# A change to a kernel

A Trainium2 kernel in raw Bass. Each change is traced through the code before it is run; then its result is given, and at the end why.

## The inputs

The reference program's inputs, by name, type and shape:

~~~text
x: float32 [8, 256, 320]
ctx_2048: float32 [8, 256, 512]
fside_S_0: float32 [256]
L0_xattn_Wq: float32 [320, 320]
L0_xattn_Wk: float32 [320, 512]
L0_xattn_Wv: float32 [320, 512]
L0_xattn_Wk_ip: float32 [320, 512]
L0_xattn_Wv_ip: float32 [320, 512]
L0_xattn_Wo: float32 [320, 320]
L0_xattn_bo: float32 [320]
L1_xattn_W_q: float32 [320, 320]
L1_xattn_W_k: float32 [512, 320]
L1_xattn_W_v: float32 [512, 320]
L1_xattn_W_k_ip: float32 [512, 320]
L1_xattn_W_v_ip: float32 [512, 320]
L1_xattn_W_out: float32 [320, 320]
L1_xattn_b_out: float32 [320]
~~~

## The kernel

This version passes the check below. Parts that the changes do not touch are left out, as marked.

~~~python
from contextlib import ExitStack
import numpy as np
import concourse.bass as bass
from concourse import mybir
F32 = mybir.dt.float32
F32R = mybir.dt.float32r
ALU = mybir.AluOpType
ACT = mybir.ActivationFunctionType
AX = mybir.AxisListType.X
B, S, C, E, H, D = 8, 256, 320, 512, 20, 16
U = 2 * B
TXT0 = 77
TXT1 = 252
NIP = 4
KEPT = 2
KC = 3
EC = 4
NG = 5
NP = H // 2
KROWS = 48
QROWS = 52
IROWS = 16
PR = 3
HR = 2
VS = 22
VW = H * VS + 10
CHUNK = (128, 128, 64)
PARTS = ((0, 1), (2,))
HALVES = (slice(0, 2), slice(2, 4))
JOBS = (("Qa", "Qb", "Kt", "Ka", "Kb", "KT", "V0", "V1", "V2"),
        ("Qa", "Qb", "Ka", "Kb", "V1", "V2", "G0", "G1"))
LOWS = (("Qa", "Qb", "Ka", "Kb", "KT"), ("Qa", "Qb", "Ka", "Kb", "G0", "G1"))
SIZE = {"Qa": 16, "Qb": 5, "Kt": 12, "KT": 3, "Ka": 24, "Kb": 8, "V0": 12, "V1": 12, "V2": 12, "G0": 4, "G1": 8}
PACE = ((13, 13, 12, 12, 11, 10, 10, 9, 8, 6), (12, 11, 11, 11, 10, 9, 9, 6, 5, 5))
FIRST = (14, 14, 14, 14, 9, 3, 2, 2, 2, 30)
LATE_MAX = ((0, 0), (1, 0))
PAIRS = (2, 1, 2, 1, 2, 1, 1, 0, 0, 0)
PAIRS_FIRST = (2, 1, 2, 1, 1, 1, 1, 1, 0, 0)
SHIFT = 7
IP_AT = ((1, 0), (1, 2))
def lay(u):
    return u // B
def job_no(u, job):
    before = 9 * u if u <= B else 9 * B + 8 * (u - B)
    return before + JOBS[lay(u)].index(job) + 1
def low_no(u, job):
    before = 5 * u if u <= B else 5 * B + 6 * (u - B)
    return before + LOWS[lay(u)].index(job) + 1
def norm_parts(u):
    return {g: (4 * g, 4 * g + 4) for g in range(NG)} if u == U - 1 else {3: (0, 16), 4: (16, H)}
def norms_no(u, g):
    return 2 * (u - B) + list(norm_parts(u)).index(g) + 1
def folded(u):
    return B <= u < U - 2
def closing_no(u):
    return u - (U - 2) + 1
def thirds(n):
    return n // 3, n // 3, n - 2 * (n // 3)
def plan(u, j):
    L, q = lay(u) if u >= 0 else 0, u * NP + j
    pace = () if u + 2 >= U else FIRST if u < 0 else PACE[lay(u + 2)]
    pieces = []
    if pace:
        before = sum(pace[:j])
        for n in thirds(pace[j]):
            ends = 0
            done = []
            for job in JOBS[lay(u + 2)]:
# ... lines 69 to 137 left out
    return out
def high_columns(m):
    return slice(128 * m, 128 * m + CHUNK[m])
def low_columns(m):
    return slice(C, C + 64) if m == 2 else slice(C + 64 + 128 * m, C + 192 + 128 * m)
LOW_PIECES = ((slice(0, 256), slice(C + 64, 2 * C)), (slice(256, C), slice(C, C + 64)))
class Once:
    def __init__(self, engine):
        self.engine, self.met = engine, {}
    def wait_ge(self, sem, value):
        if value > self.met.get(id(sem), 0):
            self.met[id(sem)] = value
            self.engine.wait_ge(sem, value)
def build(nc, xT, cT, cipT, fs, Wq0, Wk0, Wv0, Wki0, Wvi0, Wo0, bo0,
          Wq1, Wk1, Wv1, Wki1, Wvi1, Wo1, bo1, ident_d, ind_d, hm_d, outT):
    with ExitStack() as ctx:
        def sb(name, shape, dt=F32):
            return ctx.enter_context(nc.sbuf_tensor(name, shape, dt))
        def ps(name):
            return ctx.enter_context(nc.psum_tensor(name, [128, 512], F32))
        def sem(name):
            return ctx.enter_context(nc.semaphore(name))
# ... lines 160 to 162 left out
        cc = sb("cc", [128, EC, 2, S], F32R)
        chi, clo = (cc[:, :, i, :] for i in range(2))
        wq = sb("wq", [128, KC, 2 * C], F32R)
        wo = sb("wo", [128, KC, 2 * C], F32R)
        wki = sb("wki", [128, EC, 2 * C], F32R)
# ... lines 168 to 175 left out
        QP = [sb(f"QP{i}", [128, NP, 2, S], F32R) for i in range(2)]
        KP = [sb(f"KP{i}", [128, NP, S], F32R) for i in range(2)]
        qhi = sb("qhi", [128, KC, S], F32R)
        qlo = sb("qlo", [128, KC, S], F32R)
        khi = sb("khi", [128, KC, S], F32R)
        klo = sb("klo", [128, KC, S], F32R)
        VX_all = sb("VX", [128, 3 * VW])
        VX = [VX_all[:, VW * i:VW * i + VW] for i in range(3)]
        TI = VX_all[:, 0:4 * C].rearrange("p (r c n) -> p r c n", r=2, c=2)
        VY = [sb(f"VY{i}", [128, 2, VW]) for i in range(3)]
        VXh = [v[:, 0:H * VS].rearrange("p (h r) -> p h r", r=VS) for v in VX]
        VYh = [v[:, :, 0:H * VS].rearrange("p c (h r) -> p c h r", r=VS) for v in VY]
        P = sb("P", [128, PR, 2, 2, S])
        Y = sb("Y", [128, PR, 2, 2, S])
# ... lines 190 to 195 left out
        G = [flat(wkv)[:, 896 * i:896 * i + 896] for i in range(3)]
        PH = [flat(wkv)[:, 2688 + 1024 * i:2688 + 1024 * i + 1024].rearrange("p (c a s) -> p c a s", c=2, a=2) for i in range(HR)]
        Vs = [sb(f"Vs{i}", [128, 512]) for i in range(2)]
        O2 = sb("O2", [128, 2, 2, C])
        O = [O2[:, i] for i in range(2)]
# ... lines 201 to 209 left out
        ST = sb("ST", [128, 2, H, 6])
        ones = ST[:, :, :, :].rearrange("p c h r -> p (c h r)")[:, 0:128]
        gap = sb("gap", [128, S])
# ... lines 213 to 220 left out
        VB = VB_all[:, :].rearrange("p (n c) -> p n c", c=C)
# ... lines 222 to 236 left out
        def stage(flat_tile, at, n):
            return flat_tile[:, at:at + n * C].rearrange("p (k n) -> p k n", n=C)
# ... lines 239 to 247 left out
        qd = [[nc.dram_tensor(f"q{p}d{u}", shape, F32, kind="Internal").ap()
               for p, shape in enumerate(((2, 3, 128, S), (1, 3, 64, S)))] for u in range(U)]
        kd = [[nc.dram_tensor(f"k{p}d{u}", shape, F32, kind="Internal").ap()
               for p, shape in enumerate(((2, 3, 128, S), (1, 3, 64, S)))] for u in range(U)]
        cd = [nc.dram_tensor(f"cd{b}", (128, EC * 2 * S), F32, kind="Internal").ap() for b in range(B)]
        vipd = nc.dram_tensor("vipd", (B, NIP * C), F32, kind="Internal").ap()
        x1d = nc.dram_tensor("x1d", (C, B * S), F32, kind="Internal").ap()
        pe_mx, pe_sc, pe_gp, pe_pv, pe_bg = (sem(f"pe_{n}") for n in ("mx", "sc", "gp", "pv", "bg"))
        pe_nt, pe_sr, pe_ot, pe_wt, pe_op, pe_mb, pe_ip = (
            sem(f"pe_{n}") for n in ("nt", "sr", "ot", "wt", "op", "mb", "ip"))
        ac_x, ac_c, ac_exp, ac_ph, ac_bg, ac_vs, ac_sr, ac_ot, ac_wt, ac_ex, ac_mb, ac_w, ac_set, ac_ip = (
            sem(f"ac_{n}") for n in ("x", "c", "exp", "ph", "bg", "vs", "sr", "ot", "wt", "ex", "mb", "w", "set", "ip"))
        dv_q, dv_mx, dv_bg, dv_fix, dv_y, dv_nb, dv_o, dv_n2, dv_st, dv_sr, dv_ot, dv_op, dv_bd, dv_add, dv_f, dv_wt, dv_set, dv_ip, dv_vg, dv_ic = (
            sem(f"dv_{n}") for n in ("q", "mx", "bg", "fix", "y", "nb", "o", "n2", "st", "sr", "ot", "op", "bd", "add", "f", "wt", "set", "ip", "vg", "ic"))
        po_y, po_rn, po_ip, po_set, po_v, po_q, po_mix = (sem(f"po_{n}") for n in ("y", "rn", "ip", "set", "v", "q", "mix"))
        lo_x, lo_c = sem("lo_x"), sem("lo_c")
        lo_w = {n: sem(f"lo_w_{n}") for n in ("q0", "k0", "ki0", "v0", "vi0", "o0", "q1", "k1", "v1", "o1")}
# ... lines 265 to 268 left out
        l_q, l_k = sem("l_q"), sem("l_k")
# ... lines 270 to 273 left out
        def ind_ready(u):
            u = u if u < 2 else B + u % 2 if u >= B else u % 2
            return l_ind[u], 32
        def rows_landed(u):
            return l_m[u % 2], 64 * (u // 2 + 1) if u < B else 256 + 32 + 64 * ((u - B) // 2 + 1)
        def half(a, rows):
            return slice(64 * a, 64 * a + rows)
        def pack_landed(u, m):
            return l_ld[u % 2][m], 64 * (u // 2 + 1)
        def split_context(u):
            return u < B + KEPT
        def context_ready(u):
            return (lo_c, 4 * (u + 1)) if split_context(u) else (l_cc, 16 * (u - B - KEPT + 1))
        held = {}
        left = {}
        bank_of = {}
        def projected(u, job):
            return bank_of["bg", u, job]
        def tensor_program(_):
# ... lines 293 to 296 left out
            def freed(what):
# ... lines 298 to 300 left out
                elif kind == "bg":
                    pe.wait_ge(ac_bg, job_no(a, what[2]))
                    if what[2] in LOWS[lay(a)]:
                        pe.wait_ge(dv_bg, low_no(a, what[2]))
                    if lay(a) and what[2] in ("V1", "V2"):
                        pe.wait_ge(dv_vg, 2 * (a - B) + 1 + (what[2] == "V2"))
                elif kind == "sc":
                    pe.wait_ge(ac_exp, 2 * a + what[2] + 1)
# ... lines 309 to 326 left out
                elif kind == "ip":
                    pe.wait_ge(*((ac_ip, 1), (ac_ip, 2), (dv_ip, 1), (dv_ip, 2), (dv_ip, 2), (ac_ip, 5))[a])
            def take(*what):
                bank = min((b for b in pool if id(b) not in held), key=lambda b: at.get(id(b), 0))
                if id(bank) in left:
                    freed(left[id(bank)])
                left[id(bank)] = what
                held[id(bank)] = True
                bank_of[what] = bank
                return bank
            def give(bank, behind=0):
                clock[0] += 1
                at[id(bank)] = clock[0] + behind
                del held[id(bank)]
            def chain(out, pairs, signal=None, done=None):
                for n, (l, r) in enumerate(pairs):
                    rows = out[0:l.shape[1]] if len(l.shape) == 2 else out
                    made = mm(rows, l, r, start=(n == 0), stop=(n == len(pairs) - 1))
                    if n == len(pairs) - 1:
                        if signal is not None:
                            made.then_inc(signal, 1)
                        if done is not None:
                            give(done)
                    yield
            def pairs320(W, m, hi, lo):
                hs, ls = high_columns(m), low_columns(m)
                out = []
                for k in range(2):
                    out += [(W[:, k, hs], hi[:, k, 0:S]), (W[:, k, hs], lo[:, k, 0:S]), (W[:, k, ls], hi[:, k, 0:S])]
                return out + [(W[:, 2, hs], hi[:, 2, 0:S]), (W[:, 2, ls], hi[:, 2, 0:S])]
            def both(W, k):
                return W[:, k, 2 * 128:2 * 128 + 128]
            def stacked320(W, hi, lo):
                out = []
                for k in range(2):
                    out += [(both(W, k), hi[:, k, 0:S]), (W[:, k, high_columns(2)], lo[:, k, 0:S])]
                return out + [(both(W, 2), hi[:, 2, 0:S])]
            def stacked512(W, ts):
                out = []
                for k in range(EC):
                    pair = [(both(W, k), chi[:, k, ts]), (W[:, k, high_columns(2)], clo[:, k, ts])]
                    out += pair if k < EC - 1 else pair[::-1]
                return out
            def keys512(W, m, ts):
                hs, ls = high_columns(m), low_columns(m)
                out = []
                for k in range(EC):
                    out += [(W[:, k, hs], chi[:, k, ts]), (W[:, k, hs], clo[:, k, ts]), (W[:, k, ls], chi[:, k, ts])]
                return out
            def pairs512(W, ms, ts):
                out = []
                for k in range(EC):
                    out += [(W[:, 0, k, ms], chi[:, k, ts]), (W[:, 0, k, ms], clo[:, k, ts]), (W[:, 1, k, ms], chi[:, k, ts])]
                return out
            def gram(bank, ch):
                ts, wide = slice(128 * ch, 128 * ch + 128), 384 + 128 * ch
                steps = []
                for k in range(EC):
                    whole = [(slice(0, wide), chi[:, k, ts], cc[:, k, :, :].rearrange("p z s -> p (z s)")[:, 0:wide])]
                    cross = [(slice(S, S + 128), clo[:, k, ts], chi[:, k, 0:128])] if ch else []
                    steps += whole + cross if k == 0 else cross + whole
                for n, (cols, l, r) in enumerate(steps):
                    made = mm(bank[:, cols], l, r, start=(n == 0), stop=(n == len(steps) - 1))
                    if n == len(steps) - 1:
                        made.then_inc(pe_bg, 1)
                        give(bank)
                    yield
            def prepare(u):
                L = lay(u)
                for part, chunks in enumerate(PARTS):
                    bank = take("bg", u, "Qa" if part == 0 else "Qb")
                    pe.wait_ge(lo_w[f"q{L}"], 1)
                    pe.wait_ge(lo_x, 3 * (u + 1))
                    if part == 1:
                        yield from chain(bank[:, 0:S], stacked320(wq, khi, klo), pe_bg, bank)
                    else:
                        for n, m in enumerate(chunks):
                            yield from chain(bank[:, n * S:n * S + S], pairs320(wq, m, khi, klo),
                                             *((pe_bg, bank) if m == chunks[-1] else ()))
                if L == 0:
                    bank = take("bg", u, "Kt")
                    pe.wait_ge(lo_w["k0"], 1)
                    pe.wait_ge(*context_ready(u))
                    for n, _ in enumerate(chain(bank[:, 0:C], [(c, w) for w, c in pairs512(wk, slice(0, C), slice(0, 128))], pe_bg, bank)):
                        yield
                        if n == 5:
                            pe.wait_ge(lo_w["k0"], 2)
                for part, chunks in enumerate(PARTS):
                    bank = take("bg", u, "Ka" if part == 0 else "Kb")
                    pe.wait_ge(*((lo_w["k1"], 2) if L else (lo_w["ki0"], 2)))
                    pe.wait_ge(*context_ready(u))
                    lo = 0 if L else TXT0 - 1
                    if part == 1:
                        yield from chain(bank[:, lo:S], stacked512(wki, slice(lo, S)), pe_bg, bank)
                    else:
                        for n, m in enumerate(chunks):
                            yield from chain(bank[:, n * S + lo:n * S + S], keys512(wki, m, slice(lo, S)),
                                             *((pe_bg, bank) if m == chunks[-1] else ()))
                if L == 0:
                    bank = take("bg", u, "KT")
                    pe.wait_ge(ac_bg, job_no(u, "Kt"))
                    pe.wait_ge(l_w["ident"], 16)
                    for m in range(KC):
                        made = nc.tensor.transpose(bank[0:CHUNK[m], 78 * m:78 * m + TXT0],
                                                   kt[0:TXT0, 128 * m:128 * m + CHUNK[m]], ident[0:TXT0, 0:TXT0])
                        if m == KC - 1:
                            made.then_inc(pe_bg, 1)
                            give(bank)
                        yield
                for job, ch, w in (("V0", 0, wv), ("V1", 0, wvi), ("V2", 1, wvi))[L:]:
                    bank = take("bg", u, job)
                    if L:
                        pe.wait_ge(lo_w["v1"], 2)
                        pe.wait_ge(dv_ic, u - B + 1)
                    else:
                        pe.wait_ge(lo_w["v0" if job == "V0" else "vi0"], 1)
                    ts = slice(128 * ch, 128 * ch + 128)
                    n = C + NIP * L
                    yield from chain(bank[:, 0:n], [(c, v) for v, c in pairs512(w, slice(0, n), ts)], pe_bg, bank)
                for ch in range(2 * L):
                    bank = take("bg", u, f"G{ch}")
                    yield from gram(bank, ch)
# ... lines 449 to 462 left out
            def shift_rows(u):
                R = 2 * H if lay(u) == 0 else H
                bank = take("sr", u)
                pe.wait_ge(dv_mx, (u + 1) * H)
                pe.wait_ge(l_w["ident"], 16)
                for sc in range(2):
                    made = nc.tensor.transpose(bank[0:R, sc * 128:sc * 128 + 128], m_sb[:, sc, 0:R], ident[:, :])
                made.then_inc(pe_sr, 1)
                give(bank)
# ... lines 472 to 492 left out
            def quad(q, dst):
# ... lines 494 to 497 left out
                pe.wait_ge(ac_ph, 2 * k + 2)
                pe.wait_ge(ac_bg, job_no(u, "G1"))
                pe.wait_ge(dv_bg, low_no(u, "G1"))
                jobs = ((0, 0), (512, 0), (256, 1), (640, 1)) if dst == 0 else ((128, 0), (384, 1), (768, 1))
                for n, (col, src) in enumerate(jobs):
# ... lines 503 to 505 left out
            def weigh(u, g):
                L, i = lay(u), u % 3
                last = u * NP + 2 * g + 1
                pe.wait_ge(ac_exp, 2 * last + 2)
                pe.wait_ge(ac_bg, job_no(u, "V2"))
                pe.wait_ge(dv_set, 2)
                if L == 0:
# ... lines 513 to 536 left out
            def values_back(u, g):
                k, nt = (u * NG + g) % 2, 4 if lay(u) == 0 else 2
                bank = take("nt", u * NG + g)
                pe.wait_ge(ac_vs, u * NG + g + 1)
                for t in range(nt):
                    made = nc.tensor.transpose(bank[:, 128 * t:128 * t + 128], Vs[k][:, 128 * t:128 * t + 128], ident[:, :])
                made.then_inc(pe_nt, 1)
                give(bank)
# ... lines 545 to 560 left out
            def image_weights_back(u):
                bank = take("wt", u)
                pe.wait_ge(dv_wt, u - B + 1)
                for sc in range(2):
                    made = nc.tensor.transpose(bank[0:H * NIP, sc * 128:sc * 128 + 128],
                                               w4[:, sc, :, :].rearrange("p h n -> p (h n)"), ident[:, :])
                made.then_inc(pe_wt, 1)
                give(bank)
            def output(u, part):
                L = lay(u)
                bank = take("op", u, part)
                pe.wait_ge(lo_w[f"o{L}"], 1)
                pe.wait_ge(ac_ot, 2 * u + 2)
                pe.wait_ge(dv_ot, 2 * u + 2)
# ... lines 575 to 582 left out
                for n, m in enumerate(PARTS[part]):
                    M = CHUNK[m]
# ... lines 585 to 591 left out
            def last_output(u):
                for m in range(KC):
                    bank = take("op", u, m)
                    pe.wait_ge(ac_ot, 2 * u + 2)
                    pe.wait_ge(dv_ot, 2 * u + 2)
                    for k, (l, r) in enumerate(pairs320(wo, m, ahi, alo)):
                        mm(bank[0:CHUNK[m], 0:S], l, r, start=(k == 0), stop=False)
            def last_image(u):
                pe.wait_ge(ac_wt, closing_no(u))
                pe.wait_ge(ac_mb, closing_no(u))
                for m in range(KC):
                    mm(bank_of["op", u, m][0:CHUNK[m], 0:S], Mb[:, m * 128:m * 128 + CHUNK[m]], wT[:, :],
                       start=False, stop=True).then_inc(pe_op, 1)
# ... lines 605 to 617 left out
            def image_tokens(part):
                if part == 0:
# ... lines 620 to 629 left out
                    pe.wait_ge(dv_set, 3)
                    mm(bank[:, 0:128], ones, cs[:, 128:256], start=True, stop=True).then_inc(pe_ip, 1)
                    give(bank)
                else:
                    pe.wait_ge(dv_set, 4)
                    for i in range(2):
                        bank = take("ip", 3 + i)
                        pe.wait_ge(ac_ip, i + 1)
                        for m in range(KC):
                            M = CHUNK[m]
# ... lines 640 to 642 left out
                    bank = take("ip", 5)
                    mm(bank[0:B * NIP, 0:C], stack, parts[1], start=True, stop=True).then_inc(pe_ip, 1)
                    give(bank)
            def repeat(n):
                bank = take("idle", n)
                for _ in range(n):
                    mm(bank[:, :], wki[:, 0, 0:128], wki[:, 1:3, 0:256], start=True, stop=True)
                give(bank)
# ... lines 651 to 693 left out
        def two(bank, M, n):
            return bank[0:M, 0:n * S].rearrange("p (c s) -> p c s", s=S)
        def job_parts(job):
            chunks = PARTS[0 if job[1] == "a" else 1]
            return CHUNK[chunks[0]], slice(chunks[0], chunks[-1] + 1), len(chunks)
        def store(engine, dma, u, job, part, planes, dram, signal):
            for tile, zs, lows in planes:
                engine.wait_ge(ac_bg, job_no(u, job))
                if lows:
                    engine.wait_ge(dv_bg, low_no(u, job))
                if part == 0:
                    for z in range(3)[zs]:
                        dma(dram[0][:, z].rearrange("m p s -> p m s"), tile[:, 0:2, :].bitcast(F32)).then_inc(signal, 16)
                else:
                    n = len(range(3)[zs])
                    dma(dram[1][0, zs].rearrange("z p s -> p z s"),
                        tile[0:64, 2, None, :].to_broadcast([64, n, S]).bitcast(F32)).then_inc(signal, 16)
        def store_queries(engine, dma, u, part):
            store(engine, dma, u, "Qb" if part else "Qa", part, ((qhi, slice(0, 3, 2), 0), (qlo, slice(1, 2), 1)), qd[u], l_q)
        def store_keys(engine, dma, u, part):
            job = "KT" if lay(u) == 0 else "Kb" if part else "Ka"
            store(engine, dma, u, job, part, ((khi, slice(0, 2), 0), (klo, slice(2, 3), 1)), kd[u], l_k)
        def head_rows(dram, m):
            chunk = dram[m // 2][m % 2]
            return chunk.rearrange("z (d j a) s -> (z d) j a s", a=2, d=D)
        def load_queries(engine, dma, u, m):
            i, js = u % 2, slice(4 * m, min(4 * m + 4, NP))
            engine.wait_ge(l_q, 80 * (u + 1))
            engine.wait_ge(po_set, 2 + i)
            if u >= 2:
                engine.wait_ge(pe_sc, 2 * ((u - 2) * NP + js.stop))
            for a in range(2):
                dma(QP[i][half(a, KROWS), js, a, :].bitcast(F32), head_rows(qd[u], m)[:, :, a, :]).then_inc(l_ld[i][m], 16)
        def load_keys(engine, dma, u, m):
            i, js = u % 2, slice(4 * m, min(4 * m + 4, NP))
            engine.wait_ge(l_k, 80 * (u + 1))
            if u >= 2:
                engine.wait_ge(pe_sc, 2 * ((u - 2) * NP + js.stop))
            for a in range(2):
                dma(KP[i][half(a, KROWS), js, :].bitcast(F32), head_rows(kd[u], m)[:, :, a, :]).then_inc(l_ld[i][m], 16)
# ... lines 734 to 746 left out
        def scalar_program(_):
            ac = Once(nc.scalar)
            act = nc.scalar.activation
            def copy(out, src):
                return act(out, src, ACT.Copy)
            def split_x(u):
                ac.wait_ge(l_x, 32 * (u + 1))
                ac.wait_ge(l_k, 80 * u)
                if u:
                    ac.wait_ge(pe_bg, job_no(u - 1, "Qb"))
                for k in range(KC):
                    copy(khi[0:CHUNK[k], k, :], xin[0:CHUNK[k], k, :]).then_inc(ac_x, 1)
            def split_c(u):
                ac.wait_ge(l_c, 16 * (u + 1))
                if u:
                    ac.wait_ge(pe_bg, job_no(u - 1, JOBS[lay(u - 1)][-1]))
                ac.wait_ge(l_cs, 16 * (min(u, B) - KEPT))
                for k in range(EC):
                    copy(chi[:, k, :], c_sb[:, k, :]).then_inc(ac_c, 1)
            def split_w(W, src, landed, ks=slice(None)):
                ac.wait_ge(*landed)
                copy(W[:, ks, 0:C] if W in (wq, wo, wki) else W[:, 0, ks, 0:C], src).then_inc(ac_w, 1)
            def projection(u, job):
                L, b, i = lay(u), u % B, u % 3
                bank = projected(u, job)
                ac.wait_ge(pe_bg, job_no(u, job))
                if job[0] == "Q":
                    M, cs, n = job_parts(job)
                    ac.wait_ge(l_q, 80 * u)
                    copy(qhi[0:M, cs, :], two(bank, M, n)).then_inc(ac_bg, 1)
                elif job == "Kt":
                    if u:
                        ac.wait_ge(pe_bg, job_no(u - 1, "KT"))
                    copy(kt[0:TXT0, :], bank[0:TXT0, 0:C]).then_inc(ac_bg, 1)
                elif job == "KT":
                    ac.wait_ge(l_k, 80 * u)
                    copy(khi[:, 0:2, 0:TXT0], bank[:, 0:156].rearrange("p (c t) -> p c t", c=2)[:, :, 0:TXT0])
                    copy(khi[0:64, 2, 0:TXT0], bank[0:64, 156:156 + TXT0]).then_inc(ac_bg, 1)
                elif job[0] == "K":
                    M, cs, n = job_parts(job)
                    src = two(bank, M, n)
                    ac.wait_ge(l_k, 80 * u)
                    if L == 0:
                        copy(khi[0:M, cs, TXT0:S], src[:, :, TXT0:S]).then_inc(ac_bg, 1)
                    else:
                        ac.wait_ge(dv_ip, 2)
                        copy(khi[0:M, cs, TXT1:S], kip[0:M, 0, cs, NIP * b:NIP * b + NIP].bitcast(F32))
                        copy(klo[0:M, cs, TXT1:S], kip[0:M, 1, cs, NIP * b:NIP * b + NIP].bitcast(F32))
                        copy(khi[0:M, cs, 0:TXT1], src[:, :, 0:TXT1]).then_inc(ac_bg, 1)
                elif job[0] == "V":
                    src = bank[:, 0:C].rearrange("p (h d) -> p h d", d=D)
                    ac.wait_ge(dv_set, 2)
                    ac.wait_ge(pe_pv, NG * (u - 2))
                    if job == "V0":
                        copy(VXh[i][0:TXT0, :, 0:D], src[0:TXT0]).then_inc(ac_bg, 1)
                    elif job == "V1" and L == 0:
                        copy(VYh[i][64:128, 0, :, 0:D], src[64:128]).then_inc(ac_bg, 1)
                    else:
                        copy(VYh[i][:, int(job[1]) - 1, :, 0:D], src).then_inc(ac_bg, 1)
                else:
                    ch = int(job[1])
                    ac.wait_ge(pe_gp, 2 * NP * (u - B - 2))
                    ac.wait_ge(pe_bg, job_no(B - 1, "V2"))
                    copy(G[i][:, 256 * ch:256 * ch + 256], bank[:, 0:S]).then_inc(ac_bg, 1)
            def shift_rows(u):
                R = 2 * H if lay(u) == 0 else H
                ac.wait_ge(pe_sr, u + 1)
                if u:
                    ac.wait_ge(*rows_landed(u - 1))
                copy(mhi[0:R, :], bank_of["sr", u][0:R, 0:S]).then_inc(ac_sr, 1)
                if u < B:
                    rows_out(ac, nc.scalar.dma_start, u, (mhi,))
            def split(tile, n, halves):
                return tile[:, :, n, :] if halves else tile[:, n, :, :]
            def scored(q, n):
                return bank_of["sc", q, n][:, :].rearrange("p (x s) -> p x s", s=S)
            def rounded_weights(q, halves):
                k = q - B * NP
                for n in range(2):
                    ac.wait_ge(pe_sc, 2 * q + n + 1)
                    ac.wait_ge(pe_gp, 2 * (k - HR) + 2)
                    ac.wait_ge(po_y, 2 * (k - HR) + 2)
                    ac.wait_ge(pe_bg, job_no(B - 1, "V2"))
                    act(split(PH[q % HR], n, halves), scored(q, n), ACT.Exp, scale=0.25).then_inc(ac_ph, 1)
            def weights(q, halves):
                twice = {"bias": ln2[:, 0:1]} if q >= B * NP else {}
                for n in range(2):
                    ac.wait_ge(pe_sc, 2 * q + n + 1)
                    ac.wait_ge(pe_pv, (q - PR) // 2 + 1)
                    ac.wait_ge(lo_w["ki0"], 2)
                    ac.wait_ge(lo_w["v0"], 1)
                    ac.wait_ge(dv_set, 1)
                    act(split(P[:, q % PR], n, halves), scored(q, n), ACT.Exp, scale=0.25, **twice).then_inc(ac_exp, 1)
            def evacuate(u, g):
                n = u * NG + g
                w = 2 * S if u < B else S
                ac.wait_ge(pe_pv, n + 1)
                ac.wait_ge(pe_nt, n - 1)
                copy(Vs[n % 2][:, 0:w], pPV[:, 0:w]).then_inc(ac_vs, 1)
            def attention_back(u, part):
                bank = bank_of["ot", u, part]
                ac.wait_ge(pe_ot, 2 * u + part + 1)
                ac.wait_ge(pe_op, 2 * u)
                if part == 0:
                    copy(ahi[:, 0:2, :], two(bank, 128, 2)).then_inc(ac_ot, 1)
                else:
                    copy(ahi[0:64, 2, :], bank[0:64, 0:S]).then_inc(ac_ot, 1)
            def image_weights(u):
                ac.wait_ge(dv_f, 2 * (u - B) + 2)
                act(ex[:, :, :, :], t1[:, :, :, :], ACT.Exp, scale=0.25).then_inc(ac_ex, 1)
            def image_tokens(part):
                if part == 0:
                    for i in range(2):
                        ac.wait_ge(pe_ip, i + 1)
                        copy(parts[i], bank_of["ip", i][:, 0:C]).then_inc(ac_ip, 1)
                else:
                    ac.wait_ge(pe_ip, 4)
                    bank = bank_of["ip", 3]
                    copy(kip[:, 0, 0:2, :], bank[:, 0:64].rearrange("p (c n) -> p c n", n=32))
                    copy(kip[0:64, 0, 2, :], bank[0:64, 64:96]).then_inc(ac_ip, 1)
                    ac.wait_ge(pe_ip, 5)
                    bank = bank_of["ip", 4]
                    copy(vhi[:, 0:2, :], bank[:, 0:64].rearrange("p (c n) -> p c n", n=32))
                    copy(vhi[0:64, 2, :], bank[0:64, 64:96]).then_inc(ac_ip, 1)
                    ac.wait_ge(pe_ip, 6)
                    copy(vip, bank_of["ip", 5][0:B * NIP, 0:C]).then_inc(ac_ip, 1)
            def image_weights_back(u):
                ac.wait_ge(pe_wt, closing_no(u))
                ac.wait_ge(pe_op, 2 * u)
                ac.wait_ge(po_mix, U - 2 - B)
                copy(wT, bank_of["wt", u][0:H * NIP, 0:S]).then_inc(ac_wt, 1)
            def image_values(u):
                ac.wait_ge(pe_mb, closing_no(u))
                ac.wait_ge(pe_op, 2 * u)
                ac.wait_ge(po_mix, U - 2 - B)
                copy(Mb, bank_of["mb", u][0:H * NIP, 0:C]).then_inc(ac_mb, 1)
            split_x(0)
            split_w(wq, sq0, (l_w["q0"], 48))
# ... lines 885 to 898 left out
            for l in range(2):
                copy(ind[:, l, :], ind_f[l]).then_inc(ac_set, 1)
            for u in range(-1, U):
                for j in range(NP):
# ... lines 903 to 947 left out
        def vector_program(_):
            dv = Once(nc.vector)
            tt, stt = nc.vector.tensor_tensor, nc.vector.scalar_tensor_tensor
            SUB, MUL, ADD = ALU.subtract, ALU.mult, ALU.add
            own = [0]
            def low(out, src, hi):
                return tt(out, src, hi.bitcast(F32), SUB)
            def then(made):
                made.then_inc(dv_q, 1)
                own[0] += 1
            def settled():
                dv.wait_ge(dv_q, own[0])
            def split_x(u):
                ks = (2,) if 0 < u <= B + 2 else range(KC)
                for k in ks:
                    K = CHUNK[k]
                    dv.wait_ge(ac_x, 3 * u + k + 1)
                    dst = klo[:, k, :] if k < 2 else khi[64:128, 2, :]
                    low(dst, xin[0:K, k, :], khi[0:K, k, :]).then_inc(lo_x, 1)
            def split_c(u):
                for k in range(EC):
                    dv.wait_ge(ac_c, 4 * u + k + 1)
                    low(clo[:, k, :], c_sb[:, k, :], chi[:, k, :]).then_inc(lo_c, 1)
            def split_w(W, src, name, number, ks=slice(None)):
                dv.wait_ge(ac_w, number)
                if name[0] == "q":
                    for cs, ls in LOW_PIECES:
                        low(W[:, 0:2, ls], src[:, 0:2, cs], W[:, 0:2, cs])
                        made = low(W[0:64, 2, ls], src[0:64, 2, cs], W[0:64, 2, cs])
                    made.then_inc(lo_w[name], 1)
                elif name == "ki0":
                    for cs, ls in LOW_PIECES:
                        made = low(W[:, ks, ls], src[:, :, cs], W[:, ks, cs])
                    made.then_inc(lo_w[name], 1)
                else:
                    low(W[:, 1, ks, 0:C], src, W[:, 0, ks, 0:C]).then_inc(lo_w[name], 1)
            def stacked_low(u, job, out, bank, hi, cols):
                if u:
                    dv.wait_ge(dv_bg, low_no(u, job) - 1)
                dv.wait_ge(ac_bg, job_no(u, job))
                then(low(gap[0:64, cols], bank[0:64, cols], hi))
                settled()
                tt(out, gap[0:64, cols], bank[64:128, cols], ADD).then_inc(dv_bg, 1)
            def projection(u, job):
                L, b, i = lay(u), u % B, u % 3
                bank = projected(u, job)
                if job in ("Qb", "Kb"):
                    cols = slice(0, S) if job == "Qb" else slice(0, TXT1) if L else slice(TXT0, S)
                    lo, hi = (qlo, qhi) if job == "Qb" else (klo, khi)
                    stacked_low(u, job, lo[0:64, 2, cols], bank, hi[0:64, 2, cols], cols)
                    return
                if job in LOWS[L]:
                    dv.wait_ge(ac_bg, job_no(u, job))
                if job[0] == "Q":
                    M, cs, n = job_parts(job)
                    low(qlo[0:M, cs, :], two(bank, M, n), qhi[0:M, cs, :]).then_inc(dv_bg, 1)
                elif job == "KT":
                    low(klo[:, 0:2, 0:TXT0], bank[:, 0:156].rearrange("p (c t) -> p c t", c=2)[:, :, 0:TXT0], khi[:, 0:2, 0:TXT0])
                    low(klo[0:64, 2, 0:TXT0], bank[0:64, 156:156 + TXT0], khi[0:64, 2, 0:TXT0]).then_inc(dv_bg, 1)
                elif job in ("Ka", "Kb"):
                    M, cs, n = job_parts(job)
                    src = two(bank, M, n)
                    if L == 0:
                        low(klo[0:M, cs, TXT0:S], src[:, :, TXT0:S], khi[0:M, cs, TXT0:S]).then_inc(dv_bg, 1)
                    else:
                        low(klo[0:M, cs, 0:TXT1], src[:, :, 0:TXT1], khi[0:M, cs, 0:TXT1]).then_inc(dv_bg, 1)
                elif job == "V1" and L == 0:
                    dv.wait_ge(ac_bg, job_no(u, job))
                    nc.vector.memset(VYh[i][64:TXT0, 0, :, 0:D], 0.0).then_inc(dv_fix, 1)
                elif job[0] == "V" and L:
                    ch = int(job[1]) - 1
                    dv.wait_ge(ac_bg, job_no(u, job))
                    dv.wait_ge(pe_pv, NG * (u - 2))
                    dv.wait_ge(po_ip, 1)
                    copied = tt(VYh[i][:, ch, :, 16:20], bank[:, None, C:C + NIP].to_broadcast([128, H, NIP]),
                                invip[:, None, NIP * b:NIP * b + NIP].to_broadcast([128, H, NIP]), MUL)
                    if u < B + 3:
                        then(copied)
                        settled()
                        nc.vector.memset(VYh[i][:, ch, :, 20:21], 1.0).then_inc(dv_vg, 1)
                    else:
                        copied.then_inc(dv_vg, 1)
                elif job[0] == "G":
                    ch = int(job[1])
                    hi = G[i][:, 256 * ch:256 * ch + 256]
                    n = 128 if ch == 0 else 256
                    lo = G[i][:, 512 + 128 * ch:512 + 128 * ch + n]
                    dv.wait_ge(dv_bg, low_no(u, job) - 1)
                    then(low(gap[:, 0:n], bank[:, 0:n], hi[:, 0:n]))
                    settled()
                    if ch == 0:
                        stt(lo, bank[:, S:S + 128], 2.0, gap[:, 0:128], MUL, ADD).then_inc(dv_bg, 1)
                    else:
                        stt(lo[:, 128:256], bank[:, S + 128:S + 256], 2.0, gap[:, 128:256], MUL, ADD)
                        then(tt(gap[:, 0:128], gap[:, 0:128], bank[:, S:S + 128], ADD))
                        settled()
                        nc.vector.tensor_scalar(lo[:, 0:128], gap[:, 0:128], 2.0, None, MUL).then_inc(dv_bg, 1)
            def image_columns(u):
                if split_context(u):
                    dv.wait_ge(ac_c, 4 * u + 4)
                dv.wait_ge(*context_ready(u))
                dv.wait_ge(pe_bg, job_no(u - 1, "V2"))
                nc.vector.tensor_copy(wvi[:, 0, :, C:C + NIP], chi[:, :, TXT1:S].bitcast(F32))
                nc.vector.tensor_copy(wvi[:, 1, :, C:C + NIP], clo[:, :, TXT1:S].bitcast(F32)).then_inc(dv_ic, 1)
            def maximum(u, h):
                n = u * H + h
                v = bank_of["mx", n][:, :].rearrange("p (c t) -> p c t", c=2)
                dv.wait_ge(pe_mx, n + 1)
                dv.wait_ge(pe_sr, u)
                if u < B:
                    nc.vector.tensor_reduce(m_sb[:, :, h], v[:, :, 0:TXT0], AX, ALU.max)
                    nc.vector.tensor_reduce(m_sb[:, :, H + h], v[:, :, TXT0:S], AX, ALU.max).then_inc(dv_mx, 1)
                else:
                    nc.vector.tensor_reduce(m_sb[:, :, h], v[:, :, 0:TXT1], AX, ALU.max)
                    dv.wait_ge(dv_f, 2 * (u - 3 - B) + 1)
                    nc.vector.tensor_copy(ipS[u % 3][:, :, h, :], v[:, :, TXT1:S]).then_inc(dv_mx, 1)
            def shift_rows(u):
                R = 2 * H if lay(u) == 0 else H
                dv.wait_ge(ac_sr, u + 1)
                if u:
                    dv.wait_ge(*rows_landed(u - 1))
                low(mlo[0:R, :], bank_of["sr", u][0:R, 0:S], mhi[0:R, :]).then_inc(dv_sr, 1)
            def quad(q, dst):
                k, p = q - B * NP, q % PR
                dv.wait_ge(pe_gp, 2 * k + dst + 1)
                dv.wait_ge(po_y, 2 * k + dst + 1)
                y = Y[:, p, dst, :, :].rearrange("p a s -> p (a s)")
                tt(y, bank_of["gp", q, dst][:, :], y, MUL).then_inc(dv_y, 1)
            def normalize(u, g):
# ... lines 1077 to 1081 left out
                dv.wait_ge(pe_nt, n + 1)
                dv.wait_ge(lo_w["vi0"], 1)
                if u >= 2:
                    dv.wait_ge(pe_ot, 2 * (u - 1))
# ... lines 1086 to 1088 left out
                if L == 0:
# ... lines 1090 to 1092 left out
                    dv.wait_ge(dv_nb, n + 1)
                    tt(od, ta[:, :, :], tb[:, :, :], ADD).then_inc(dv_o, 1)
                else:
                    rb = rs[:, 0:2, :, None].to_broadcast([128, 2, 4, D])
# ... lines 1097 to 1105 left out
            def image_softmax(u):
                k = u - B
                bc = lambda a: a[:, :, :, None].to_broadcast([128, 2, H, NIP])
                dv.wait_ge(po_rn, norms_no(u, NG - 1))
                tt(t1[:, :, :, :], ST[:, :, :, 0:NIP], bc(rn), MUL).then_inc(dv_st, 1)
                dv.wait_ge(dv_st, k + 1)
                tt(t1[:, :, :, :], t1[:, :, :, :], ipS[u % 3][:, :, :, :], ADD).then_inc(dv_f, 1)
                dv.wait_ge(dv_f, 2 * k + 1)
                then(nc.vector.tensor_reduce(mx[:, :, :], t1[:, :, :, :], AX, ALU.max))
                settled()
                tt(t1[:, :, :, :], t1[:, :, :, :], bc(mx), SUB).then_inc(dv_f, 1)
# ... lines 1117 to 1130 left out
            def image_add(u):
                od = O[u % 2][:, :, :]
                dv.wait_ge(dv_o, (u + 1) * NG)
                dv.wait_ge(po_mix, u - B + 1)
                tt(od, od, TI[:, 0], ADD).then_inc(dv_add, 1)
            def attention_back(u, part):
                bank = bank_of["ot", u, part]
                dv.wait_ge(ac_ot, 2 * u + part + 1)
                if part == 0:
                    low(alo[:, :, :], two(bank, 128, 2), ahi[:, 0:2, :]).then_inc(dv_ot, 1)
                else:
                    low(ahi[64:128, 2, :], bank[0:64, 0:S], ahi[0:64, 2, :]).then_inc(dv_ot, 1)
            def output(u, part):
                L, b = lay(u), u % B
# ... lines 1145 to 1148 left out
                for n, m in enumerate(PARTS[part]):
                    M = CHUNK[m]
# ... lines 1151 to 1157 left out
            def last_output(u):
                dv.wait_ge(l_r[u % 2], 32 * (u // 2 + 1))
                for m in range(KC):
                    M = CHUNK[m]
                    dst = xres[0:M, u % 2, m, :]
                    dv.wait_ge(pe_op, 2 * u + m + 1)
                    nc.vector.scalar_tensor_tensor(dst, bank_of["op", u, m][0:M, 0:S], bo[1][0:M, m:m + 1], dst,
                                                   ADD, ADD).then_inc(dv_op, 1)
            def image_sums():
                dv.wait_ge(l_w["const"], 16 * 6)
                dv.wait_ge(l_w["ident"], 16)
                tt(csq[:, :, :], cip[:, :, :], cip[:, :, :], MUL).then_inc(dv_set, 1)
                nc.vector.tensor_reduce(stack, ident[:, :].rearrange("p (k n) -> p n k", n=B * NIP), AX, ADD).then_inc(dv_set, 1)
            def image_tokens(part):
                if part == 0:
# ... lines 1173 to 1185 left out
            def image_values(u):
# ... lines 1187 to 1196 left out
                for v, dst in ((vhi, bdh), (vlo, bdl)):
                    for k in range(KC):
                        K = CHUNK[k]
# ... lines 1200 to 1270 left out
        def gpsimd_program(_):
            po = Once(nc.gpsimd)
            tt = nc.gpsimd.tensor_tensor
            SUB, ADD, MUL, POW = ALU.subtract, ALU.add, ALU.mult, ALU.pow
            def split_x(u):
                for k in range(2):
                    po.wait_ge(ac_x, 3 * u + k + 1)
                    tt(klo[:, k, :], xin[:, k, :], khi[:, k, :].bitcast(F32), SUB).then_inc(lo_x, 1)
            def split_c(u):
                for k in range(EC):
                    po.wait_ge(ac_c, 4 * u + k + 1)
                    tt(clo[:, k, :], c_sb[:, k, :], chi[:, k, :].bitcast(F32), SUB).then_inc(lo_c, 1)
# ... lines 1283 to 1295 left out
            def weights(q, halves):
                k, p = q - B * NP, q % PR
                for ch in range(2):
                    po.wait_ge(ac_exp, 2 * q + (2 if halves else ch + 1))
                    po.wait_ge(ac_ph, 2 * k + (2 if halves else ch + 1))
                    po.wait_ge(pe_pv, (q - PR) // 2 + 1)
                    po.wait_ge(lo_w["k1"], 2)
                    po.wait_ge(lo_w["v1"], 2)
                    y, w, r = (t.rearrange("p a s -> p (a s)") for t in (Y[:, p, ch, :, :], P[:, p, ch, :, :], PH[q % HR][:, ch, :, :]))
                    tt(y, w, r.bitcast(F32), SUB).then_inc(po_y, 1)
# ... lines 1306 to 1319 left out
            def norms(u, g):
                hs = slice(*norm_parts(u)[g])
                n = hs.stop - hs.start
                po.wait_ge(dv_n2, norms_no(u, g))
                po.wait_ge(dv_st, u - B)
                tt(rn[:, :, hs], n2[:, :, hs], mhalf[:, 0:2 * n].rearrange("p (c h) -> p c h", c=2), POW).then_inc(po_rn, 1)
# ... lines 1326 to 1372 left out
            def load320(dst, src, signal, lo, n, at):
                dma(dst[:, 0:2, at:at + n], src[0:256, lo:lo + n].rearrange("(c p) n -> p c n", p=128)).then_inc(signal, 16)
                dma(dst[0:64, 2, at:at + n], src[256:320, lo:lo + n]).then_inc(signal, 16)
            def load512(dst, src, signal):
                dma(dst, src.rearrange("(c p) n -> p c n", p=128)).then_inc(signal, 16)
            def load_twice(dst, src, signal):
                dma(dst[64:128, 2, :], src[256:320, :]).then_inc(signal, 16)
                load320(dst, src, signal, 0, C, 0)
            def load_ctx(u):
                if u:
                    sp.wait_ge(lo_c, 4 * u)
                load512(c_sb[:, :, :], cT[:, (u % B) * S:(u % B) * S + S], l_c)
            def keep_context(u):
                sp.wait_ge(lo_c, 4 * (u + 1))
                dma(cd[u], cc[:, :, :, :].rearrange("p k z s -> p (k z s)").bitcast(F32)).then_inc(l_cs, 16)
            def load_kept(u):
                sp.wait_ge(l_cs, 16 * (u - B - KEPT + 1))
                sp.wait_ge(pe_bg, job_no(u - 1, JOBS[1][-1]))
                dma(cc[:, :, :, :].rearrange("p k z s -> p (k z s)").bitcast(F32), cd[u - B]).then_inc(l_cc, 16)
# ... lines 1392 to 1404 left out
            def shift_rows(u):
                rows_out(sp, dma, u, (mlo,) if u < B else (mhi, mlo))
            def last_result(u):
                for m in range(KC):
                    sp.wait_ge(dv_op, 2 * u + m + 1)
                    dma(outT[128 * m:128 * m + CHUNK[m], (u % B) * S:(u % B) * S + S],
                        xres[0:CHUNK[m], u % 2, m, :]).then_inc(l_out, 16)
            def load_x(u):
                if u:
                    sp.wait_ge(lo_x, 3 * u)
                if u >= B:
                    sp.wait_ge(l_x1[u - B], 48)
                load320(xin, x1d if u >= B else xT, l_x, (u % B) * S, S, 0)
            def load_image_values(u):
                sp.wait_ge(l_vip, 16)
                sp.wait_ge(po_mix, u - B)
                dma(VB_all[:, :], vipd[u - B:u - B + 1, :].to_broadcast([128, NIP * C])).then_inc(l_vb, 16)
            def load_residual(u):
                if u >= 2:
                    if u - 2 < B:
                        sp.wait_ge(l_x1[u - 2], 48)
                    else:
                        sp.wait_ge(l_out, 48 * (u - 2 - B + 1))
                if u >= B:
                    sp.wait_ge(l_x1[u - B], 48)
                load320(xres[:, u % 2], x1d if u >= B else xT, l_r[u % 2], (u % B) * S, S, 0)
            def result(u, part):
                b = u % B
                to, signal = (x1d, l_x1[b]) if u < B else (outT, l_out)
                sp.wait_ge(dv_op, 2 * u + part + 1)
                for m in PARTS[part]:
                    dma(to[128 * m:128 * m + CHUNK[m], b * S:b * S + S],
                        xres[0:CHUNK[m], u % 2, m, :]).then_inc(signal, 16)
# ... lines 1438 to 1543 left out
def kernel(**inputs):
# ... lines 1545 to 1549 left out
    T = lambda a: _np.ascontiguousarray(a.T)
    def col(v):
        out = _np.zeros((3, 128), v.dtype)
        out[0], out[1], out[2, :64] = v[0:128], v[128:256], v[256:320]
        return T(out)
# ... lines 1555 to 1565 left out
    P = lambda a: _np.ascontiguousarray(a[:, order])
# ... lines 1567 to 1582 left out
    for name, a in arrays.items():
        a = _np.ascontiguousarray(a)
        feeds[f"in_{name}"] = a
        args.append(nc.dram_tensor(f"in_{name}", a.shape, _mybir.dt.from_np(a.dtype), kind="ExternalInput").ap())
    args.append(nc.dram_tensor("out_T", (C, B * S), _mybir.dt.float32, kind="ExternalOutput").ap())
# ... lines 1588 to 1592 left out
~~~

## The check

Each version is built for the chip and then run in the instruction-level simulator with its race detector on. The run must end, and the outputs must be finite and agree with the reference within bounds. A version can fail by a data race, a semaphore race, a deadlock, NaN or inf, wrong values, a read of memory that it has not written, or a refusal by the build. The simulator fills memory that was never written with NaN and refuses most reads of bytes that still belong to an earlier tile.

## Change 1, to the kernel above

~~~diff
--- before.py
+++ after.py
@@ -27,12 +27,12 @@
 CHUNK = (128, 128, 64)
 PARTS = ((0, 1), (2,))
 HALVES = (slice(0, 2), slice(2, 4))
-JOBS = (("Qa", "Qb", "Kt", "Ka", "Kb", "KT", "V0", "V1", "V2"),
+JOBS = (("Qa", "Qb", "Kt", "K0", "K1", "Kb", "KT", "V0", "V1", "V2"),
         ("Qa", "Qb", "Ka", "Kb", "V1", "V2", "G0", "G1"))
-LOWS = (("Qa", "Qb", "Ka", "Kb", "KT"), ("Qa", "Qb", "Ka", "Kb", "G0", "G1"))
-SIZE = {"Qa": 16, "Qb": 5, "Kt": 12, "KT": 3, "Ka": 24, "Kb": 8, "V0": 12, "V1": 12, "V2": 12, "G0": 4, "G1": 8}
-PACE = ((13, 13, 12, 12, 11, 10, 10, 9, 8, 6), (12, 11, 11, 11, 10, 9, 9, 6, 5, 5))
-FIRST = (14, 14, 14, 14, 9, 3, 2, 2, 2, 30)
+LOWS = (("Qa", "Qb", "K0", "K1", "Kb", "KT"), ("Qa", "Qb", "Ka", "Kb", "G0", "G1"))
+SIZE = {"Qa": 16, "Qb": 5, "Kt": 12, "KT": 3, "Ka": 24, "K0": 8, "K1": 8, "Kb": 8, "V0": 12, "V1": 12, "V2": 12, "G0": 4, "G1": 8}
+PACE = ((12, 12, 11, 11, 10, 9, 9, 9, 7, 6), (12, 11, 11, 11, 10, 9, 9, 6, 5, 5))
+FIRST = (14, 14, 14, 14, 2, 2, 2, 2, 2, 30)
 LATE_MAX = ((0, 0), (1, 0))
 PAIRS = (2, 1, 2, 1, 2, 1, 1, 0, 0, 0)
 PAIRS_FIRST = (2, 1, 2, 1, 1, 1, 1, 1, 0, 0)
@@ -41,10 +41,10 @@
 def lay(u):
     return u // B
 def job_no(u, job):
-    before = 9 * u if u <= B else 9 * B + 8 * (u - B)
+    before = 10 * u if u <= B else 10 * B + 8 * (u - B)
     return before + JOBS[lay(u)].index(job) + 1
 def low_no(u, job):
-    before = 5 * u if u <= B else 5 * B + 6 * (u - B)
+    before = 6 * u
     return before + LOWS[lay(u)].index(job) + 1
 def norm_parts(u):
     return {g: (4 * g, 4 * g + 4) for g in range(NG)} if u == U - 1 else {3: (0, 16), 4: (16, H)}
@@ -391,6 +391,17 @@
                         made.then_inc(pe_bg, 1)
                         give(bank)
                     yield
+            def wide_keys(bank, m):
+                n = S - TXT0 + 1
+                for k in range(EC):
+                    mm(bank[:, 0:2 * n].rearrange("p (z t) -> p z t", z=2), wki[:, k, high_columns(m)], cc[:, k, :, TXT0 - 1:S],
+                       start=(k == 0), stop=False)
+                    yield
+                    made = mm(bank[:, 0:n], wki[:, k, low_columns(m)], chi[:, k, TXT0 - 1:S], start=False, stop=(k == EC - 1))
+                    if k == EC - 1:
+                        made.then_inc(pe_bg, 1)
+                        give(bank)
+                    yield
             def prepare(u):
                 L = lay(u)
                 for part, chunks in enumerate(PARTS):
@@ -411,7 +422,12 @@
                         yield
                         if n == 5:
                             pe.wait_ge(lo_w["k0"], 2)
-                for part, chunks in enumerate(PARTS):
+                for m in range(2 - 2 * L):
+                    bank = take("bg", u, f"K{m}")
+                    pe.wait_ge(lo_w["ki0"], 2)
+                    pe.wait_ge(*context_ready(u))
+                    yield from wide_keys(bank, m)
+                for part, chunks in list(enumerate(PARTS))[1 - L:]:
                     bank = take("bg", u, "Ka" if part == 0 else "Kb")
                     pe.wait_ge(*((lo_w["k1"], 2) if L else (lo_w["ki0"], 2)))
                     pe.wait_ge(*context_ready(u))
@@ -782,6 +798,9 @@
                     ac.wait_ge(l_k, 80 * u)
                     copy(khi[:, 0:2, 0:TXT0], bank[:, 0:156].rearrange("p (c t) -> p c t", c=2)[:, :, 0:TXT0])
                     copy(khi[0:64, 2, 0:TXT0], bank[0:64, 156:156 + TXT0]).then_inc(ac_bg, 1)
+                elif job in ("K0", "K1"):
+                    ac.wait_ge(l_k, 80 * u)
+                    copy(khi[:, int(job[1]), TXT0:S], bank[:, 1:S - TXT0 + 1]).then_inc(ac_bg, 1)
                 elif job[0] == "K":
                     M, cs, n = job_parts(job)
                     src = two(bank, M, n)
@@ -982,8 +1001,7 @@
                 else:
                     low(W[:, 1, ks, 0:C], src, W[:, 0, ks, 0:C]).then_inc(lo_w[name], 1)
             def stacked_low(u, job, out, bank, hi, cols):
-                if u:
-                    dv.wait_ge(dv_bg, low_no(u, job) - 1)
+                dv.wait_ge(dv_bg, low_no(u, job) - 1)
                 dv.wait_ge(ac_bg, job_no(u, job))
                 then(low(gap[0:64, cols], bank[0:64, cols], hi))
                 settled()
@@ -991,6 +1009,14 @@
             def projection(u, job):
                 L, b, i = lay(u), u % B, u % 3
                 bank = projected(u, job)
+                if job in ("K0", "K1"):
+                    m, n = int(job[1]), S - TXT0 + 1
+                    dv.wait_ge(dv_bg, low_no(u, job) - 1)
+                    dv.wait_ge(ac_bg, job_no(u, job))
+                    then(low(gap[:, TXT0:S], bank[:, 1:n], khi[:, m, TXT0:S]))
+                    settled()
+                    tt(klo[:, m, TXT0:S], gap[:, TXT0:S], bank[:, n + 1:2 * n], ADD).then_inc(dv_bg, 1)
+                    return
                 if job in ("Qb", "Kb"):
                     cols = slice(0, S) if job == "Qb" else slice(0, TXT1) if L else slice(TXT0, S)
                     lo, hi = (qlo, qhi) if job == "Qb" else (klo, khi)
~~~

### Trace

1. The hunks, in order.
 - Tables: `JOBS[0]` replaces "Ka" by "K0","K1". `LOWS[0]` likewise. `SIZE` gains K0=8 and K1=8. `PACE[0]` and `FIRST` are retuned.
 - `job_no` uses 10 per layer-0 unit; `low_no` becomes `6 * u`.
 - New `wide_keys(bank, m)` on TensorE: one PSUM bank, `wki`, `cc`, `pe_bg`.
 - `prepare`: layer 0 takes K0, K1, then Kb; layer 1 keeps Ka, Kb.
 - ScalarE `projection`: new branch writes `khi[:, m, 77:256]`, increments `ac_bg`.
 - `stacked_low`: the guard `if u` goes.
 - VectorE `projection`: new branch writes `gap`, then `klo`, increments `dv_bg`.

2. Do the counts agree? `JOBS[0]` is Qa,Qb,Kt,K0,K1,Kb,KT,V0,V1,V2, which is 10 names. At u=B, `10*u` and `10*B + 0` agree. `LOWS[0]` has 6 (Qa,Qb,K0,K1,Kb,KT) and `LOWS[1]` has 6, so `6*u` holds for both layers. ScalarE increments `ac_bg` once for K0 and once for K1; VectorE increments `dv_bg` once each. TensorE increments `pe_bg` once per job at k=3. The three sequences keep the same relative order, so the numbering closes.

3. Do the step totals match the pacing? `wide_keys` yields twice per k, 4 times, which is 8 = SIZE. Layer-0 total is 16+5+12+8+8+8+3+36 = 96. `PACE[0]` is 12+12+11+11+10+9+9+9+7+6 = 96. `FIRST` is 56+10+30 = 96. Layer 1 stays at 89 on both sides. In `FIRST`, the old cut put KT's end (68) at 65+3; the new cut puts KT's end (60) after j=5 (56+2+2). V0 still begins after it, and the last slot is still 30. The body of `plan` is partly left out, so its use of these tables is not checked further.

4. Does `wide_keys` compute the same sum? n = 256-76 = 180, so 2n = 360 fp32 columns, 1440 bytes, inside one 2 KiB bank. The first matmul writes columns 0:360 with start: `wki` high × (`chi`,`clo`) at tokens 76..255, giving A in 0:180 and B in 180:360. The second adds low × `chi` to 0:180 with start False. The Trainium skill says start clears the written-bits of the bank and then sets those of the columns written; here the k=0 matmul covers all 360, so every later write accumulates. The second half has no matmul marked stop: its last writer is the k=3 wide one with `stop=False`. The skill says the last flag has no observable effect, and the closing matmul is later on the same in-order TensorE, so its `pe_bg` covers both halves. The three products are the same as in `keys512`.

5. Are the operands legal? Stationary: `high_columns(0)`=0:128, `low_columns(0)`=384:512, `low_columns(1)`=512:640; all are 128 wide inside 2C=640. Moving: `cc[:, k, :, 76:256]`, [128,2,180], matching the out view [128,2,180]. 360 is below 512 columns. Start 76 and length 180 are even, the same token start that `lo = TXT0 - 1` gave. `repeat` already sends a 3-D moving operand (`wki[:, 1:3, 0:256]`). The definition of `mm` is left out.

6. Are the inputs ready? `pe.wait_ge(lo_w["ki0"], 2)` and `context_ready(u)` = (`lo_c`, 4(u+1)) precede each job; both planes of `cc` are covered, since `clo` is made after `chi`. The next `split_c` waits on `pe_bg` for V2 of u-1, which is behind K0 and K1.

7. ScalarE reads `bank[:, 1:180]`, 179 columns, into `khi[:, m, 77:256]`, 179. Is `khi` free? It holds split x for the Q jobs, and is stored by DMA for u-1. The `pe_bg` wait for K0 (u=0: 4; u=7: 74) lies behind Qb, and TensorE matmuls finish in program order. `ac.wait_ge(l_k, 80 * u)` covers the stores. It closes.

8. VectorE branch: `gap[:, 77:256]` = `bank[:, 1:180]` − `khi`, all 179 wide; then `klo` = `gap` + `bank[:, 181:360]`, 179 wide. Each instruction has one PSUM input, which is what the skill demands (two would read the second as zeros). The RAW on `gap` is held by `then(...)` and `settled()`, necessary because the skill warns that same-engine order alone leaves stale reads. No `l_k` wait stands here, but `ac_bg` of this job follows ScalarE's `l_k` wait. ScalarE's read of the bank also ends before VectorE's, by the same `ac_bg`, so no bank collision arises.

9. Is reuse of `gap` ordered? K0 at u=0 waits `dv_bg` ≥ 2, the end of Qb's add. K1 waits 3 and Kb waits 4, each the previous reader. With the guard removed, Qb at u=0 waits 1, Qa's own earlier increment on this engine. No cycle forms provided VectorE issues jobs in `LOWS` order, which the counting needs anyway. G jobs of layer 1 wait likewise.

10. Is `klo` read too early? `store_keys` for u<B uses "KT" for both parts: `ac_bg` and `dv_bg` of KT, low number 6u+6, after K0, K1 and Kb. KT writes tokens 0:77 and K0/K1 77:256, together the full row.

11. Bank turnover: `freed` for kind "bg" waits `ac_bg` job_no and, as K0 and K1 are in `LOWS[0]`, `dv_bg` low_no. So the bank is not overwritten before VectorE's second read. Could one extra bank taken per unit make TensorE wait for an evacuation queued behind its own later work? `take` picks the bank released longest ago; the pool's size and the order of evacuations in `plan` are left out, so this is not settled.

12. Numerics: `khi` now rounds A alone, and `klo` takes (A−khi)+B. B comes from `clo`, so it is small, and the split still adds to A+B up to rounding of the low part, as `stacked_low` already does. `Kb`, V and Q are unaltered.

13. Does a printed line still name "Ka" for layer 0? The uses in `prepare` fall under part 0, which `[1 - L:]` skips when L=0. `store_keys` uses "KT". Any left-out line naming it is not guessed at.

14. Weighing: no fault emerges from the printed lines. The riskiest new access is the second VectorE read of `bank[:, 181:360]` with `gap` reuse, closed by `dv.wait_ge(dv_bg, low_no(u, job) - 1)`, `settled()` and the `dv_bg` wait in `freed`. The remaining risk is a cycle through bank turnover in unseen lines. The forecast is a pass.

Verdict before the run: it passes the check (chance of passing: 84 in 100).

### Result

The version passed the check. It also gave the right result on a Trainium2 chip.

## Why change 1 passed

A near version failed with a data race:

~~~text
RaceCondition: Single-core race (core 0)
WRITE(gap) without proper synchronization with prior op READ(gap) which is DVE instruction #42, but this WRITE is only synchronized with DVE instructions through #41.
Prior Instruction I-8643 : DVE TensorTensor wait:S[dv_q]>=7 out=[dt.float32r@klo_set+333:[[768, 128], [1, 179]]] in=[dt.float32@gap_set+77:[[256, 128], [1, 179]], dt.float32@pB4_set+181:[[512, 128], [1, 179]]] op=AluOpType.add  update:S[dv_bg]++1
[cut]
~~~

From that version to this one:

~~~diff
--- before.py
+++ after.py
@@ -1002,6 +1002,5 @@
                     low(W[:, 1, ks, 0:C], src, W[:, 0, ks, 0:C]).then_inc(lo_w[name], 1)
             def stacked_low(u, job, out, bank, hi, cols):
-                if u:
-                    dv.wait_ge(dv_bg, low_no(u, job) - 1)
+                dv.wait_ge(dv_bg, low_no(u, job) - 1)
                 dv.wait_ge(ac_bg, job_no(u, job))
                 then(low(gap[0:64, cols], bank[0:64, cols], hi))
~~~

The easiest place to break was `gap`, the one scratch tile that Qb, K0, K1 and Kb all use in turn. Each job writes it with `then(low(gap...` and reads it in the closing `tt(..., ADD)`. That add's `dv_bg` increment shows that the read is over; the `settled()` inside the job does not, because it waits on `dv_q` for the write before that read.

The rule comes from the message: on VectorE, a compute write after a compute read of the same bytes still needs a wait or an explicit drain. The near version kept `if u:`, so at u=0 Kb skipped `dv.wait_ge(dv_bg, low_no(u, job) - 1)`. The prior reader it names has out `klo_set+333` = 256+77, hence m=1, and bank offset 181: it is K1's add, DVE #42. The later write was ordered only through #41. The writer is not printed; it is likely Kb's `low(gap[0:64, cols], ...)` at u=0.

Here the wait is unconditional: Kb at u=0 waits for 4, which is K1's increment. K0 and K1 carry the same wait in their own branch, for 2 and 3.

The guard also stood in the passing kernel. There the previous `gap` reader before Kb was Qb, with Ka between. What ordered that pair is not wholly printed.

The trace in hindsight. The forecast was right. Step 9 decided it: it counts the waits 2, 3 and 4 at u=0 for K0, K1 and Kb, and the near version's message shows what the last of these prevents. Step 8 supports it by separating the `dv_q` wait inside a job. 

Step 11 left bank turnover open, since the pool and the order of evacuations are not printed; the pass settles that the simulator run does not deadlock. Steps 3, 5 and 13 also leaned on unseen lines (`plan`, `mm`, any remaining use of "Ka"); the run ended with right values, and a chip run gave the right result. Step 9's proviso, that VectorE issues jobs in `LOWS` order, was an assumption that the result bears out.

To carry over. When a change adds users of a shared scratch tile, check that every writer, the first unit included, has a wait (or an explicit drain) that covers the previous reader, such as a wait on that reader's increment or on that of a later compute instruction of its engine; a wait on the earlier write does not cover the read.
